# A change to a kernel

A Trainium2 kernel in raw Bass for eight cores. Each change is traced through the code before it is run; then its result is given, and at the end why.

## The inputs

From the reference program:

~~~python
kernel_name = 'mk_decoder_preln_d1_seqx_r4_e43b97'
~~~

The reference program's inputs, by name, type and shape, before any split over the cores:

~~~text
x: float32 [16, 112, 512]
ctx_2048: float32 [16, 375, 512]
mask_BxS2_ik0: int32 [16, 375]
L0_attn_Wq: float32 [512, 512]
L0_attn_Wk: float32 [512, 512]
L0_attn_Wv: float32 [512, 512]
L0_attn_Wo: float32 [512, 512]
L0_attn_Wdown: float32 [32, 32]
L0_attn_Wup: float32 [32, 32]
L0_xattn_Wq: float32 [512, 512]
L0_xattn_bq: float32 [512]
L0_xattn_Wk: float32 [512, 512]
L0_xattn_bk: float32 [512]
L0_xattn_Wv: float32 [512, 512]
L0_xattn_bv: float32 [512]
L0_xattn_Wo: float32 [512, 512]
L0_xattn_bo: float32 [512]
L0_xattn_ln_gamma: float32 [512]
L0_xattn_ln_beta: float32 [512]
L0_xattn_residual_scale: float32 []
L0_ffn_W1: float32 [2048, 512]
L0_ffn_W2: float32 [512, 2048]
L0_ffn_W3: float32 [2048, 512]
~~~

## The kernel

This version passes the check below. Parts that the changes do not touch are left out, as marked.

~~~python
import math
from contextlib import ExitStack
import concourse.bass as bass
from concourse import mybir
F32 = mybir.dt.float32
F32R = mybir.dt.float32r
I32 = mybir.dt.int32
ALU = mybir.AluOpType
ACT = mybir.ActivationFunctionType
AX_X = mybir.AxisListType.X
CORES = 8
B, T, D = 16, 112, 512
NB = B // CORES
S = 375
H, DH = 16, 32
F = 2048
P = 128
KC = D // P
HQ = P // DH
PT = NB * T
QT = HQ * T
KT = 3
KP = S // KT
SE = S + 1
EPS = 1e-5
SCALE = float(DH) ** -0.5
CLIP = 50.0
TOP, BOTTOM = math.exp(CLIP), math.exp(-CLIP)
HC = 256
CHUNKS = F // HC
FT = F // P
HSCALE = float(F) ** -0.5
W2T = 4
# ... lines 34 to 62 stand in the diff
    pe.matmul(out, w[0], m[0], start=start, stop=False)
    pe.matmul(out, w[0], m[1], start=False, stop=False)
# ... lines 65 to 80 stand in the diff
        home = {}
        cursor = [nc.sbuf_base]
        def sb(name, shape, dt=F32):
            home[name] = -(-cursor[0] // 32) * 32
            cursor[0] = home[name] + 4 * math.prod(shape[1:])
            return nc.alloc_sbuf_tensor_at(name, shape, dt, offset=home[name])
        def over(name, first, shape, dt=F32):
            return nc.alloc_sbuf_tensor_at(name, shape, dt, offset=home[first])
        def sem(name):
            return scope.enter_context(nc.semaphore(name))
        s = {n: sem(n) for n in SEMS}
        x_in = [sem(f"x_in_{j}") for j in range(NB)]
        arrived = {(n, h): sem(f"in_{n}_{h}") for n in SPLITS for h in range(2)}
        slots = [[sb(f"slot{n}_{part}", [P, KC * D], F32R) for part in ("hi", "lo")] for n in range(6)]
        raw = [sb(f"raw{n}", [P, KC * D]) for n in range(2)]
        x = sb("x", [T, NB, D])
        xn_rows = sb("xn", [P, NB * D])
# ... lines 98 to 115 stand in the diff
        bq, bk = sb("bq", [P, KC]), sb("bk", [P, KC])
        mask, maskf, bound = sb("mask", [KP, NB * KT], I32), sb("maskf", [KP, NB * KT]), sb("bound", [KP, NB * KT])
        rs, rs2 = sb("rs", [P, 1]), sb("rs2", [P, 1])
        st, mv = sb("st", [T, NB, 6]), sb("mv", [T, NB, 2])
        veps, rstd = sb("veps", [T, NB]), sb("rstd", [T, NB])
        yst, ymv, ysc = sb("yst", [T, NB, 6]), sb("ymv", [T, NB, 2]), sb("ysc", [T, NB, 4])
        mx, bias = sb("mx", [T, KC, HQ]), sb("bias", [T, KC, HQ])
# ... lines 123 to 129 stand in the diff
        e = work[0:T, 1024:1024 + 2 * QT].rearrange("t (b h q) -> t b h q", b=2, h=HQ)
        pt = work[0:T, 1920:1920 + 2 * QT].rearrange("t (b n) -> t b n", b=2)
        oraw = work[:, 2816:2816 + NB * QT].rearrange("p (j n) -> p j n", j=NB)
        e2 = work[0:KP, 0:2 * HQ * QT].rearrange("p (b h n) -> p b h n", b=2, h=HQ)
        rz = cross[:, KC * PT:KC * PT + NB * QT].rearrange("p (b h t) -> p b h t", b=2 * NB, h=2)
        on = cross[:, KC * PT + NB * QT:KC * PT + 2 * NB * QT].rearrange("p (b h t) -> p b h t", b=2 * NB, h=2)
        bo_row, ones_row = work[0:1, 4032:4032 + D], ones[0:1, :]
# ... lines 137 to 145 stand in the diff
        def context(n):
            return [part[:, 0:KC * SE].rearrange("p (c s) -> p c s", c=KC) for part in slots[SLOT[f"ctx{n}"]]]
# ... lines 148 to 154 stand in the diff
        def source(name):
            return {"wv": wv_raw, "ctx0": ctx0_raw}.get(name) if name in ("wv", "ctx0") else raw[STAGED.index(name) % 2][:]
        def halves(name, half):
            if name[:3] == "ctx":
                r = slice(2 * half, 2 * half + 2)
# ... lines 160 to 189 stand in the diff
                    elif name == "xo":
                        src = dram[name].rearrange("(h r) (m n) -> r h m n", h=HQ, m=KC)
                        dst = source(name).rearrange("p (h n) -> p h n", h=HQ)
                        hs_ = slice(2 * half, 2 * half + 2)
                        for mt in range(KC):
                            sp.dma_start(dst[DH * mt:DH * (mt + 1), hs_], src[:, hs_, mt]).then_inc(arrived[name, half], 16)
                        continue
                    else:
                        n = KC * D // 2
                        dst = source(name)[:, half * n:(half + 1) * n]
# ... lines 200 to 206 left out
            for g in range(HQ):
                r = slice(DH * g, DH * g + DH)
                sp.dma_start(down_bd[r, r], dram["wdown_t"]).then_inc(s["diag_in"], 16)
                sp.dma_start(up_bd[r, r], dram["wup"]).then_inc(s["diag_in"], 16)
            load("wv")
            load("ctx0")
            for dst, name in ((bq[:], "bq"), (bk[:], "bk"), (mask[:], "mask")):
# ... lines 214 to 220 stand in the diff
            for name in STAGED[3:]:
                load(name)
                if name == "xo":
                    sp.wait_ge(s["split_lo"], lo_count("ctx0", 1))
                    sp.dma_start(bo_row, dram["bo"]).then_inc(s["bo_in"], 16)
            for j in range(NB):
                sp.wait_ge(s["out_ready"], j + 1)
# ... lines 228 to 230 left out
        def _(pool):
# ... lines 232 to 239 left out
            def normalise(u):
                pool.wait_ge(s["rtotal_done"], u + 1)
                pool.tensor_tensor(e[:, u % 2], e[:, u % 2], rtotal[:, u % 2].unsqueeze(2).to_broadcast([T, HQ, T]),
                                   ALU.mult).then_inc(s["norm_done"], 1)
            def delta_scale(j):
                pool.wait_ge(s["yaggr_done"], j + 1)
                for step, (a, b, op) in enumerate(((ymv[:, j, 1:2], rs2[0:T], ALU.mult), (ysc[:, j, 0:1], eps[0:T, 0:1], ALU.add),
                                                   (ysc[:, j, 1:2], minus_half[0:T, 0:1], ALU.pow), (ysc[:, j, 2:3], rs[0:T], ALU.mult))):
                    if step:
                        pool.wait_ge(s["ysc_step"], 4 * j + step)
# ... lines 250 to 275 stand in the diff
            pool.memset(minus_half[:], -0.5).then_inc(s["consts_done"], 1)
            pool.memset(ones[:], 1.0).then_inc(s["consts_done"], 1)
            pool.wait_ge(s["consts_done"], 3)
            for j in range(NB):
                inverse_deviation(0, (j,))
            for part in bd:
                pool.memset(f32(part[:]), 0.0).then_inc(s["kbd_zeroed"], 1)
            for u in range(UNITS):
                normalise(u)
            inverse_deviation(1, range(NB))
            pool.wait_ge(s["wide_in"], 48)
# ... lines 287 to 318 stand in the diff
                    last = pe.transpose(out[:, c * T:(c + 1) * T], xn[:, j, c * P:(c + 1) * P], ident[0:T, 0:T])
                last.then_inc(s["xt_ready"], 1)
            def project(name, mts, out, ready, staged=False):
                w = weight(name)
                for o, mt in enumerate(mts):
                    for c in range(KC):
                        if staged and o == 0 and c % 2 == 0:
                            split_ready(name, c // 2)
                        last = three_pass(pe, out[:, o * PT:(o + 1) * PT], both(w, slice(None), c, slice(mt * P, (mt + 1) * P)),
                                          both(xt, slice(None), c), c == 0, c == KC - 1)
                last.then_inc(s[ready], 1)
            def rows(name, j, tokens, out, first=True):
                w = weight(name)
                for c in range(KC):
                    last = three_pass(pe, out, both(tokens, slice(None), c, slice(j * T, (j + 1) * T)), both(w, slice(None), c),
                                      first and c == 0, c == KC - 1)
                return last
            def context_keys(n, mt):
                w, ctx, out = weight("xk"), context(n), bank[4 + mt % 2]
                for c in range(KC):
                    last = three_pass(pe, out[:, 0:SE], both(w, slice(None), c, slice(mt * P, (mt + 1) * P)),
# ... lines 340 to 384 left out
            def cross_attend(s_):
                j, kt = s_ // KT, s_ % KT
                for h in range(HQ):
                    out = out_bank(j, h // 2)
                    pe.wait_ge(s["clip_done"], HQ * s_ + h + 1)
                    for sums in range(2):
                        at = (2 * sums + h % 2) * T
                        for mt in range(KC):
                            head = mt * HQ + h
                            w = ones[:, 0:DH] if sums else v2[:, j, kt, head * DH:(head + 1) * DH]
                            last = pe.matmul(out[DH * mt:DH * (mt + 1), at:at + T], w, e2[:, s_ % 2, h, mt * T:(mt + 1) * T],
                                             start=kt == 0 and at == 0, stop=kt == KT - 1, skip_group_check=True)
                last.then_inc(s["cav_ready"], 1)
            def cross_output(j, parts=range(KC)):
# ... lines 399 to 402 left out
                for c in parts:
                    pe.wait_ge(s["cot_lo"], 2 * j + c // 2 + 1)
                    last = three_pass(pe, out, both(xt, slice(None), c, slice(j * T, (j + 1) * T)), both(w, slice(None), c),
# ... lines 406 to 464 stand in the diff
            pe.wait_ge(s["xt_lo_done"], 2)
            project("wk", (0, 1), bank[0], "k_ready", staged=True)
            project("wk", (2, 3), bank[1], "k_ready")
            pe.wait_ge(s["diag_in"], 16 * 2 * HQ)
            pe.matmul(bank[5][:, 0:P], down_bd, down_bd, start=True, stop=True)
            pe.matmul(bank[5][:, P:2 * P], down_bd, up_bd, start=True, stop=True).then_inc(s["folds_ready"], 1)
# ... lines 471 to 539 left out
            for s_ in range(NB * KT):
# ... lines 541 to 543 left out
                if s_ == KT + 1:
                    split_ready("xo")
                    pe.wait_ge(s["bo_in"], 16)
                    cross_output(0)
            cross_attend(NB * KT - 1)
            transpose_x(2, 0, out_bank(0, 1))
# ... lines 550 to 572 stand in the diff
                for half in which:
# ... lines 574 to 583 stand in the diff
                act.activation(xt[0][:, :, j * T:(j + 1) * T], src[:, 0:QT].rearrange("p (c t) -> p c t", c=KC),
                               ACT.Copy).then_inc(s["xt_hi_done"], 1)
            def diagonal_hi(mts, src, done):
                for o, mt in enumerate(mts):
                    for g in range(HQ):
                        r = slice(DH * g, DH * (g + 1))
                        dst, part = bd[0][r, mt, :, g], src[r, o * PT:(o + 1) * PT].rearrange("p (j t) -> p j t", j=NB)
                        last = act.activation(dst, part, ACT.Copy)
# ... lines 592 to 599 left out
            def exp(u):
# ... lines 601 to 605 left out
                for h in range(HQ):
                    last = act.activation(e[:, u % 2, h], bank[u % 4][0:T, h * T:(h + 1) * T], ACT.Exp, bias=bias[:, mt, h:h + 1],
                                          scale=SCALE, accum_out=total[:, u % 2, h:h + 1])
# ... lines 609 to 621 left out
            def cross_exp(s_):
                if s_ >= 2:
                    act.wait_ge(s["cav_ready"], s_ - 1)
                for h in range(HQ):
                    act.wait_ge(s["cs_ready"], HQ * s_ + h + 1)
                    act.activation(e2[:, s_ % 2, h], bank[h][0:KP, 0:QT], ACT.Exp, scale=SCALE).then_inc(s["cexp_done"], 1)
            def cross_out_hi(j):
# ... lines 629 to 656 stand in the diff
            split_hi("wk", (1,))
            split_hi("wq")
            split_hi("wv")
            act.wait_ge(s["kbd_zeroed"], 2)
# ... lines 661 to 663 left out
            for half in range(2):
                act.wait_ge(s["q_ready"], half + 1)
                act.activation(qraw[:, 2 * half:2 * half + 2].rearrange("p c n -> p (c n)"), bank[2 + half][:, 0:2 * PT],
                               ACT.Copy).then_inc(s["qraw_done"], 1)
# ... lines 668 to 674 stand in the diff
            for half in range(2):
                act.wait_ge(s["qf_ready"], half + 1)
                act.activation(xt[0][:, 2 * half:2 * half + 2].rearrange("p c n -> p (c n)"), bank[6 + half][:, 0:2 * PT],
                               ACT.Copy).then_inc(s["q_hi_done"], 1)
            act.wait_ge(s["small_in"], 64)
# ... lines 680 to 707 left out
            for s_ in range(NB * KT):
                cross_exp(s_)
                if s_ == KT:
                    cross_out_hi(0)
                if s_ in CROSS_SPLITS:
# ... lines 713 to 750 stand in the diff
                    dve.bn_stats(st[:, j], x[:, j]).then_inc(s["stats_done"], 1)
                dve.wait_ge(s["stats_done"], n + 1)
                dve.memset(fence[:], 0.0)
                for j in rows_:
                    dve.bn_aggr(mv[:, j], st[:, j]).then_inc(s["aggr_done"], 1)
            def apply(r, rows_, ready):
                dve.wait_ge(s["rstd_done"], ready)
                for j in rows_:
                    dve.tensor_scalar(xn[:, j], x[:, j], mv[:, j, 0:1], rstd[:, j:j + 1], ALU.subtract, ALU.mult).then_inc(s["xn_done"], 1)
            def x_lo(r, j, src):
                dve.wait_ge(s["xt_hi_done"], NB * r + j + 1)
                dve.tensor_tensor(xt[1][:, :, j * T:(j + 1) * T], src[:, 0:QT].rearrange("p (c t) -> p c t", c=KC),
                                  f32(xt[0][:, :, j * T:(j + 1) * T]), ALU.subtract).then_inc(s["xt_lo_done"], 1)
            def diagonal_lo(mts, src, hi_done, done):
                dve.wait_ge(s[hi_done], mts[-1] + 1)
                for o, mt in enumerate(mts):
                    for g in range(HQ):
                        r = slice(DH * g, DH * (g + 1))
                        hi, lo = bd[0][r, mt, :, g], bd[1][r, mt, :, g]
                        part = src[r, o * PT:(o + 1) * PT].rearrange("p (j t) -> p j t", j=NB)
# ... lines 771 to 794 left out
                dve.tensor_tensor(x[:, j], src[0:T, :], x[:, j], ALU.add).then_inc(s["x1_done"], 1)
# ... lines 796 to 807 left out
            def cross_out_lo(j):
                for p in range(2):
                    dve.wait_ge(s["cot_hi"], 2 * j + p + 1)
                    part = slice(2 * p, 2 * p + 2), slice(j * T, (j + 1) * T)
# ... lines 812 to 819 left out
            def delta_gamma(j):
# ... lines 821 to 823 left out
                dve.scalar_tensor_tensor(out=xn[:, j], in0=out_bank(j, 0)[0:T, :], scalar=ymv[:, j, 0:1], in1=gamma,
                                         op0=ALU.subtract, op1=ALU.mult).then_inc(s["yg_done"], 1)
            def add_delta(j):
                dve.wait_ge(s["ysc_step"], 4 * j + 4)
                dve.wait_ge(s["yg_done"], j + 1)
                dve.wait_ge(s["xb_done"], j + 1)
                dve.memset(fence[:], 0.0)
# ... lines 831 to 865 stand in the diff
            for j in range(NB):
                dve.wait_ge(x_in[j], 16)
# ... lines 868 to 876 left out
            dve.wait_ge(s["folds_ready"], 1)
            dve.tensor_copy(fold_q[:], bank[5][:, 0:P]).then_inc(s["folds_done"], 1)
            dve.tensor_copy(fold_v[:], bank[5][:, P:2 * P]).then_inc(s["folds_done"], 1)
            for half in range(2):
# ... lines 881 to 888 stand in the diff
                                  f32(xt[0][:, 2 * half:2 * half + 2].rearrange("p c n -> p (c n)")), ALU.subtract).then_inc(s["q_lo_done"], 1)
            dve.wait_ge(s["small_in"], 64)
# ... lines 891 to 914 left out
            dve.tensor_copy(maskf[:], mask[:]).then_inc(s["mask_step"], 1)
            dve.wait_ge(s["mask_step"], 1)
            dve.tensor_scalar(bound[:], maskf[:], 0.5, TOP, ALU.is_gt, ALU.mult).then_inc(s["mask_step"], 1)
            dve.wait_ge(s["mask_step"], 2)
            dve.tensor_scalar(bound[:], bound[:], BOTTOM, None, ALU.add).then_inc(s["mask_step"], 1)
            dve.tensor_scalar(rs[:], rs[:], 0.0, 0.3, ALU.max, ALU.min).then_inc(s["rs_step"], 1)
            dve.wait_ge(s["rs_step"], 1)
            dve.tensor_tensor(rs2[:], rs[:], rs[:], ALU.mult).then_inc(s["rs_step"], 1)
# ... lines 923 to 935 left out
            dve.wait_ge(s["mask_step"], 3)
            for s_ in range(KT + 1):
                clip(s_)
                if s_ in CROSS_SPLITS:
                    split_lo(*CROSS_SPLITS[s_])
            cross_out(0)
            cross_out_lo(0)
            clip(KT + 1)
            delta_statistics(0)
            clip(KT + 2)
            delta_gamma(0)
            add_delta(0)
            statistics(2, (0,))
            cross_out(1)
# ... lines 950 to 989 stand in the diff
def layouts(i):
    import numpy as np
# ... lines 992 to 995 left out
    def hidden(w):
        return w.T.reshape(KC, P, CHUNKS, HC).transpose(2, 1, 0, 3).reshape(CHUNKS, P, KC * HC)
# ... lines 998 to 1029 left out
    dram = {n[3:]: nc.dram_tensor(n, a.shape, mybir.dt.from_np(a.dtype), kind="ExternalInput").ap() for n, a in cores[0].items()}
# ... lines 1031 to 1034 left out
~~~

## The check

Each version is built for the chip and then run in the instruction-level simulator with its race detector on. The run must end, and the outputs must be finite and agree with the reference within bounds. A version can fail by a data race, a semaphore race, a deadlock, NaN or inf, wrong values, a read of memory that it has not written, or a refusal by the build. The simulator fills memory that was never written with NaN and refuses most reads of bytes that still belong to an earlier tile.

## Change 1, to the kernel above

~~~diff
--- before.py
+++ after.py
@@ -34,29 +34,21 @@
 PIECES = FT // W2T
 UNITS = NB * KC
 TS = 4
-HSLOTS = 6
-GROUP = FT // 2
-FFN_STEPS = [("rows", 0), ("rows", 1), ("turn", 0), ("rows", 2), ("turn", 1), ("had", 0), ("had", 1), ("rows", 3), ("turn", 2),
-             ("had", 2), ("had", 3), ("up", 8), ("turn", 3), ("had", 4), ("had", 5), ("up", 9), ("had", 6), ("had", 7), ("up", 10),
-             ("had", 8), ("up", 11), ("had", 9), ("up", 12), ("had", 10), ("up", 13), ("had", 11), ("up", 14), ("had", 12),
-             ("up", 15), ("had", 13), ("down", 0), ("had", 14), ("down", 1), ("had", 15)] + [("down", n) for n in range(2, FT)]
-HIDDEN_ORDER = [f for step, n in FFN_STEPS for f in ((2 * n, 2 * n + 1) if step == "turn" else (n,) if step == "up" else ())]
-FFN_SPLITS = {("had", 1): "g0", ("had", 3): "g1", ("had", 7): "f6", ("had", 8): "f7", ("had", 12): "g2", ("had", 14): "g3"}
-FFN_SPLITS_LO = {("had", 1): "g0", ("up", 8): "g1", ("up", 10): "f6", ("up", 11): "f7", ("up", 14): "g2", ("down", 0): "g3"}
-FLY_AFTER = {("up", 9): (3, 4), ("up", 11): (7, 4), ("up", 12): (7, 8), ("up", 15): (11, 4)}
-GROUP_AFTER = {("up", 13): 0}
+ITEMS = [(j, c) for block in range(2) for j in range(NB) for c in range(TS * block, TS * block + TS)]
+LEVELS = [(width, j, n) for block in range(2) for j in range(NB)
+          for width, n in ((2, 2 * block), (2, 2 * block + 1), (4, block)) + ((8, 0),) * block]
+QUADS = (0, 2, 1, 3)
 CROSS_SPLITS = {0: ("f1", (0,)), 1: ("f1", (1,)), 2: ("f2", (0,)), 4: ("f2", (1,))}
 SLOT = {"wk": 0, "wq": 1, "wv": 2, "ctx0": 0, "xk": 4, "ctx1": 1, "xv": 5, "wo": 3, "xq": 4, "xo": 0,
-        "f0": 3, "f1": 1, "f2": 5, "f3": 4, "f4": 2, "f5": 0, "g0": 3, "g1": 1, "f6": 5, "f7": 4, "g2": 2, "g3": 0}
+        "f0": 3, "f1": 1, "f2": 5, "f3": 4, "f4": 2, "f5": 0, "f6": 3, "f7": 1, "g0": 5, "g1": 4, "g2": 2, "g3": 0}
 SPLITS = list(SLOT)
 STAGED = [n for n in SPLITS if n not in ("wv", "ctx0")]
-def on_pool(name, half):
-    return name[0] in "fg" and half == 1
 def hi_count(name, half):
     return 2 * SPLITS.index(name) + half + 1
 def lo_count(name, half):
-    done = [(n, h) for n in SPLITS for h in range(2) if on_pool(n, h) == on_pool(name, half)]
-    return done.index((name, half)) + 1
+    return hi_count(name, half)
+def level_count(width, j, n):
+    return 2 * LEVELS.index((width, j, n)) + 2
 def f32(ap):
     return ap.bitcast(F32)
 def three_pass(pe, out, w, m, start, stop):
@@ -65,16 +57,16 @@
     return pe.matmul(out, w[1], m[0], start=False, stop=stop)
 def both(pair, *index):
     return [part[index] for part in pair]
-SEMS = ("zeroed kbd_zeroed consts_done w2_step rows_ready rsilu_done rhf_done turned ident_in diag_in had_in small_in wide_in bo_in "
+SEMS = ("zeroed kbd_zeroed consts_done rows_ready rsilu_done rhf_done turned ht_done odd_done near_step ident_in diag_in had_in small_in wide_in bo_in "
         "stats_done aggr_done veps_done rstd_done xn_done xt_ready xt_hi_done xt_lo_done "
-        "folds_ready folds_done had_done split_hi split_lo pool_lo "
+        "folds_ready folds_done split_hi split_lo "
         "k_ready kbd_hi_done kbd_lo_done q_ready qraw_done qf_ready q_hi_done q_lo_done v_ready v_done "
         "ck_ready ck_done cv_ready cv_done "
         "sc_ready mx_done bias_done exp_done rtotal_done norm_done pt_ready pt_done av_ready oraw_done "
         "of_ready ot_hi_done ot_lo_done y1_ready x1_done "
         "cq_ready q2_done cs_ready clip_done cexp_done cav_ready "
         "rz_done on_done cot_hi cot_lo y2_ready ystats_done yaggr_done ysc_step yg_done xb_done x2_done "
-        "mask_step rs_step gate_ready up_ready silu_done hf_done h_hi_done h_lo_done hd_ready hd_done "
+        "mask_step rs_step hd_ready "
         "fly_step hid_hi_done hid_lo_done y3_ready out_ready out_done").split()
 def build(nc, dram):
     with ExitStack() as scope:
@@ -98,18 +90,16 @@
         xn = xn_rows[0:T, :].rearrange("t (j d) -> t j d", j=NB)
         xt = [sb(f"xt_{part}", [P, KC, PT], F32R) for part in ("hi", "lo")]
         bd = [sb(f"bd_{part}", [P, KC, NB, HQ, T], F32R) for part in ("hi", "lo")]
-        hs = [sb(f"hs_{part}", [P, KC * SE], F32R) for part in ("hi", "lo")]
-        keys = over("keys", "hs_hi", [P, NB * KC * SE])
+        keys = sb("keys", [P, NB * KC * SE])
         cross = over("cross", "bd_hi", [P, KC * PT + 2 * NB * QT])
         k2 = keys[:].rearrange("p (j c s) -> p j c s", j=NB, c=KC)
         q2 = cross[:, 0:KC * PT].rearrange("p (c n) -> p c n", c=KC)
         work = sb("work", [P, 7680])
         ident = sb("ident", [P, P])
-        had = sb("had", [P, P], F32R)
+        had = sb("had", [P, P])
         fold_q, fold_v = sb("fold_q", [P, P]), sb("fold_v", [P, P])
         gamma_beta = sb("gamma_beta", [P, 2 * D])
         gamma, beta = gamma_beta[0:T, 0:D], gamma_beta[0:T, D:2 * D]
-        w2_diff = [gamma_beta[:], xn_rows[:]]
         bv = sb("bv", [KP, D])
         ones = sb("ones", [KP, T])
         eps, minus_half = sb("eps", [P, NB]), sb("minus_half", [P, NB])
@@ -123,7 +113,7 @@
         total, rtotal = sb("total", [T, 2, HQ]), sb("rtotal", [T, 2, HQ])
         fence = sb("fence", [1, 1])
         bank = [scope.enter_context(nc.psum_tensor(f"bank{n}", [P, 512], F32)) for n in range(8)]
-        down_bd, up_bd, had_raw = work[:, 0:P], work[:, P:2 * P], work[:, 2 * P:3 * P]
+        down_bd, up_bd = work[:, 0:P], work[:, P:2 * P]
         ctx0_raw, wv_raw = work[:, 2816:2816 + KC * S], work[:, 4608:4608 + KC * D]
         v = work[0:T, 0:NB * D].rearrange("t (j d) -> t j d", j=NB)
         qraw = work[:, 1024:1024 + KC * PT].rearrange("p (c n) -> p c n", c=KC)
@@ -137,9 +127,8 @@
         v2 = work[0:KP, 4608:4608 + NB * KT * D].rearrange("p (j k d) -> p j k d", j=NB, k=KT)
         fly = [work[:, n * FT * PT:(n + 1) * FT * PT].rearrange("p (f t) -> p f t", f=FT) for n in range(2)]
         gs = work[:, 2 * FT * PT:2 * FT * PT + 2 * HC].rearrange("p (b t) -> p b t", b=2)
-        at = FT * PT - NB * TS * HC
-        rows_h = work[0:T, at:at + NB * TS * HC].rearrange("t (i n) -> t i n", n=HC)
-        hsplit = [part[:, 0:HSLOTS * PT].rearrange("p (b t) -> p b t", b=HSLOTS) for part in hs]
+        rows_h = keys[0:T, 0:4 * HC].rearrange("t (i n) -> t i n", n=HC)
+        ht = keys[:, 4 * HC:4 * HC + 2 * PT].rearrange("p (b n) -> p b n", b=2)
         hid = [part[:].rearrange("p c j h t -> p (c j h t)").rearrange("p (f t) -> p f t", f=FT) for part in bd]
         def weight(name):
             return [part[:].rearrange("p (c d) -> p c d", c=KC) for part in slots[SLOT[name]]]
@@ -148,7 +137,6 @@
         QUERY_BANK = (4, 5, 6, 7)
         def out_bank(j, pair):
             return bank[4 + 2 * j + pair]
-        GATE_BANK, UP_BANK = (2, 3), (0, 1)
         def chunk(c, which):
             n = KC * HC
             return [part[:, which * n:(which + 1) * n].rearrange("p (c d) -> p c d", c=KC) for part in slots[SLOT[f"f{c}"]]]
@@ -160,30 +148,26 @@
                 src = source(name)[:, 0:KC * S].rearrange("p (c s) -> p c s", c=KC)[:, r]
                 return [src] + [part[:, r, 0:S] for part in context(int(name[3]))]
             r = slice(half * KC * D // 2, (half + 1) * KC * D // 2)
-            src = w2_diff[int(name[1]) % 2] if name[0] == "g" and half else source(name)[:, r]
+            src = source(name)[:, r]
             return [src] + [part[:, r] for part in slots[SLOT[name]]]
         def slot_free(eng, name):
             for sem_name, value in {
                     "ctx0": (("k_ready", 2),), "ctx1": (("q_ready", 2),), "xq": (("ck_ready", 8),), "xo": (("cv_ready", 3),),
                     "f0": (("y1_ready", 2),), "f1": (("cv_ready", 6),), "f2": (("cv_ready", 6),), "f3": (("cq_ready", KC),),
-                    "f4": (("x1_done", 1),), "f5": (("y2_ready", 2),), "g0": (("rows_ready", TS + 1),), "g1": (("rows_ready", TS + 2),),
-                    "f6": (("rows_ready", TS + 3),), "f7": (("rows_ready", TS + 4),), "g2": (("up_ready", 2),), "g3": (("up_ready", 4),),
+                    "f4": (("x1_done", 1),), "f5": (("y2_ready", 2),), "f6": (("rows_ready", TS + 1),), "f7": (("rows_ready", TS + 2),),
+                    "g0": (("rows_ready", TS + 3),), "g1": (("rows_ready", TS + 4),),
+                    "g2": (("rows_ready", 3 * TS + 1),), "g3": (("rows_ready", 3 * TS + 2),),
             }.get(name, ()):
                 eng.wait_ge(s[sem_name], value)
-        GROUP_STEPS = 2 * (2 * 2 + 1)
-        def hidden_source(f):
-            return bank[6 + f % 2][:, 0:PT] if f < 2 * TS else fly[1][:, f]
         block = scope.enter_context(nc.Block())
         @block.sync
         def _(sp):
             def load(name):
                 before = STAGED[STAGED.index(name) - 2] if name in STAGED[2:] else None
                 for half in range(2):
-                    if before and before[0] == "g" and half == 1:
-                        sp.wait_ge(s["w2_step"], 2 * int(before[1]) + 2)
-                    elif before:
+                    if before:
                         for h in range(2) if before[:3] == "ctx" or name[:3] == "ctx" else (half,):
-                            sp.wait_ge(s["pool_lo" if on_pool(before, h) else "split_lo"], lo_count(before, h))
+                            sp.wait_ge(s["split_lo"], lo_count(before, h))
                     if name[:3] == "ctx":
                         n = KC * S // 2
                         dst = source(name)[:, half * n:(half + 1) * n]
@@ -214,7 +198,7 @@
                 sp.dma_start(dst, dram[name]).then_inc(s["small_in"], 16)
             sp.dma_start(rs[:], dram["rs"].to_broadcast([P, 1])).then_inc(s["small_in"], 16)
             load("xk")
-            sp.dma_start(had_raw, dram["had"]).then_inc(s["had_in"], 16)
+            sp.dma_start(had[:], dram["had"]).then_inc(s["had_in"], 16)
             sp.dma_start(gamma, dram["gamma"].to_broadcast([T, D])).then_inc(s["wide_in"], 16)
             sp.dma_start(beta, dram["beta"].to_broadcast([T, D])).then_inc(s["wide_in"], 16)
             sp.dma_start(bv[:], dram["bv"].to_broadcast([KP, D])).then_inc(s["wide_in"], 16)
@@ -250,26 +234,6 @@
                     pool.tensor_tensor(ysc[:, j, step:step + 1], a, b, op).then_inc(s["ysc_step"], 1)
             def add_beta(j):
                 pool.tensor_tensor(x[:, j], x[:, j], beta, ALU.add).then_inc(s["xb_done"], 1)
-            def split_lo(name, parts=(0, 1)):
-                pool.wait_ge(s["split_hi"], hi_count(name, 1))
-                n = KC * D // 4
-                r = slice(parts[0] * n, (parts[-1] + 1) * n)
-                src, hi, lo = (a[:, r] for a in halves(name, 1))
-                last = pool.tensor_tensor(lo, src, f32(hi), ALU.subtract)
-                if parts[-1]:
-                    last.then_inc(s["pool_lo"], 1)
-            def w2_stage(p):
-                name = f"g{p}"
-                for half in range(2):
-                    pool.wait_ge(arrived[name, half], 16)
-                if p >= 2:
-                    pool.wait_ge(s["pool_lo"], lo_count(f"g{p - 2}", 1))
-                    pool.wait_ge(s["split_lo"], lo_count(f"g{p - 2}", 0))
-                n = KC * D // 2
-                a, b = source(name)[:, 0:n], source(name)[:, n:2 * n]
-                pool.tensor_tensor(w2_diff[p % 2], a, b, ALU.subtract).then_inc(s["w2_step"], 1)
-                pool.wait_ge(s["w2_step"], 2 * p + 1)
-                pool.tensor_tensor(a, a, b, ALU.add).then_inc(s["w2_step"], 1)
             pool.memset(down_bd, 0.0).then_inc(s["zeroed"], 1)
             pool.memset(up_bd, 0.0).then_inc(s["zeroed"], 1)
             pool.memset(eps[:], EPS).then_inc(s["consts_done"], 1)
@@ -287,32 +251,15 @@
             pool.wait_ge(s["xn_done"], 4)
             for j in range(NB):
                 add_beta(j)
-            split_lo("f0")
-            split_lo("f1")
             delta_scale(0)
             inverse_deviation(2, (0,))
-            split_lo("f2")
             delta_scale(1)
-            split_lo("f3", (0,))
             inverse_deviation(2, (1,))
-            split_lo("f3", (1,))
-            split_lo("f4")
-            split_lo("f5")
-            pool.wait_ge(s["x2_done"], NB)
-            pool.wait_ge(s["xt_ready"], 3 * NB)
-            for p in range(0, PIECES, 2):
-                w2_stage(p)
-                w2_stage(p + 1)
-                split_lo(f"g{p}")
-                split_lo(f"g{p + 1}")
-                if p == 0:
-                    split_lo("f6")
-                    split_lo("f7")
         @block.tensor
         def _(pe):
             def split_ready(name, half=None):
                 for h in range(2) if half is None else (half,):
-                    pe.wait_ge(s["pool_lo" if on_pool(name, h) else "split_lo"], lo_count(name, h))
+                    pe.wait_ge(s["split_lo"], lo_count(name, h))
             def transpose_x(r, j, out):
                 pe.wait_ge(s["xn_done"], NB * r + j + 1)
                 for c in range(KC):
@@ -406,59 +353,38 @@
                                       False, c == KC - 1)
                 if KC - 1 in parts:
                     last.then_inc(s["y2_ready"], 1)
-            def up_rows(j, c):
-                i = TS * j + c
-                if i >= 4:
-                    pe.wait_ge(s["rhf_done"], i - 3)
+            def up_rows(p):
+                j, c = ITEMS[p]
+                if p >= 4:
+                    pe.wait_ge(s["rhf_done"], p - 3)
                 for which in range(2):
                     split_ready(f"f{c}", which)
                     w = chunk(c, which)
                     for kc in range(KC):
-                        last = three_pass(pe, bank[i % 4][0:T, which * HC:(which + 1) * HC], both(xt, slice(None), kc, slice(j * T, (j + 1) * T)),
+                        last = three_pass(pe, bank[p % 4][0:T, which * HC:(which + 1) * HC], both(xt, slice(None), kc, slice(j * T, (j + 1) * T)),
                                           both(w, slice(None), kc), kc == 0, kc == KC - 1)
                 last.then_inc(s["rows_ready"], 1)
-            def turn(c):
+            def turn(p):
+                pe.wait_ge(s["rhf_done"], p + 1)
+                if p >= 2:
+                    pe.wait_ge(s["near_step"], 2 * (p - 1))
                 for t in range(2):
-                    f = 2 * c + t
-                    if f >= 2:
-                        pe.wait_ge(s["h_lo_done"], HIDDEN_ORDER.index(f - 2) + 1)
-                    for j in range(NB):
-                        pe.wait_ge(s["rhf_done"], TS * j + c + 1)
-                        last = pe.transpose(bank[6 + f % 2][:, j * T:(j + 1) * T], rows_h[:, TS * j + c, t * P:(t + 1) * P], ident[0:T, 0:T])
-                    last.then_inc(s["turned"], 1)
-            def up(f):
-                c, t, n = f // 2, f % 2, f - 2 * TS
-                for which, (ready, read) in enumerate((("gate_ready", "silu_done"), ("up_ready", "hf_done"))):
-                    out = GATE_BANK[f % 2] if which == 0 else UP_BANK[f % 2]
-                    if n >= 2:
-                        pe.wait_ge(s[read], n - 1)
-                    else:
-                        pe.wait_ge(s["rhf_done"], (2 * TS - 1 + n, 2 * TS - 3 + n)[which])
-                    if t == 0:
-                        split_ready(f"f{c}", which)
-                    w = chunk(c, which)
-                    for kc in range(KC):
-                        last = three_pass(pe, bank[out][:, 0:PT], both(w, slice(None), kc, slice(t * P, (t + 1) * P)),
-                                          both(xt, slice(None), kc), kc == 0, kc == KC - 1)
-                    last.then_inc(s[ready], 1)
-            def hadamard(f):
-                pe.wait_ge(s["h_lo_done"], HIDDEN_ORDER.index(f) + 1)
-                if f >= 2:
-                    pe.wait_ge(s["hd_done"], f - 1)
-                out = bank[4 + f % 2][:, 0:PT]
-                pe.matmul(out, had[:], hsplit[0][:, f % HSLOTS], start=True, stop=False)
-                pe.matmul(out, had[:], hsplit[1][:, f % HSLOTS], start=False, stop=True).then_inc(s["hd_ready"], 1)
-            def down(f):
-                pe.wait_ge(s["hid_lo_done"], f // 2 + 1)
-                group, t = f // GROUP, f % GROUP
-                name = f"g{t // 2}"
-                split_ready(name, group)
-                at = group * 2 * D + t % 2 * D
-                for j in range(NB):
+                    last = pe.transpose(bank[4 + p % 2][:, t * T:(t + 1) * T], rows_h[:, p % 4, t * P:(t + 1) * P], ident[0:T, 0:T])
+                last.then_inc(s["turned"], 1)
+            def hadamard(p):
+                pe.wait_ge(s["ht_done"], p + 1)
+                pe.matmul(bank[4 + p % 2][:, PT:2 * PT], had[:], ht[:, p % 2], start=True, stop=True).then_inc(s["hd_ready"], 1)
+            def down(j, quad):
+                pe.wait_ge(s["hid_lo_done"], KC * j + QUADS.index(quad) + 1)
+                for f in range(4 * quad, 4 * quad + 4):
+                    group, t = f // 8, f % 8
+                    name = f"g{t // 2}"
+                    split_ready(name, group)
+                    at = group * 2 * D + t % 2 * D
                     last = three_pass(pe, bank[6 + j][0:T, :], both(hid, slice(None), f, slice(j * T, (j + 1) * T)),
                                       [part[:, at:at + D] for part in slots[SLOT[name]]], f == 0, f == FT - 1)
-                    if f == FT - 1:
-                        last.then_inc(s["y3_ready"], 1)
+                if quad == QUADS[-1]:
+                    last.then_inc(s["y3_ready"], 1)
             pe.wait_ge(s["ident_in"], 16)
             for j in range(NB):
                 transpose_x(0, j, bank[6 + j])
@@ -550,23 +476,27 @@
             cross_output(1)
             pe.wait_ge(s["cexp_done"], HQ * NB * KT)
             pe.wait_ge(s["xt_lo_done"], 5)
-            for c in range(TS):
-                up_rows(0, c)
-                if c == TS - 2:
+            pe.wait_ge(s["had_in"], 16)
+            for p in range(len(ITEMS)):
+                if p == TS:
+                    pe.wait_ge(s["xt_lo_done"], 6)
+                up_rows(p)
+                if p >= 1:
+                    turn(p - 1)
+                if p >= 2:
+                    hadamard(p - 2)
+                if p == TS - 2:
                     transpose_x(2, 1, out_bank(1, 1))
-            pe.wait_ge(s["xt_lo_done"], 6)
-            pe.wait_ge(s["had_done"], 1)
-            for step, n in FFN_STEPS:
-                if step == "rows":
-                    up_rows(1, n)
-                elif step == "turn":
-                    turn(n)
-                elif step == "up":
-                    up(n)
-                elif step == "had":
-                    hadamard(n)
-                else:
-                    down(n)
+            last = len(ITEMS) - 1
+            down(0, QUADS[0])
+            turn(last)
+            hadamard(last - 1)
+            down(0, QUADS[1])
+            hadamard(last)
+            down(0, QUADS[2])
+            down(0, QUADS[3])
+            for quad in QUADS:
+                down(1, quad)
         @block.scalar
         def _(act):
             def split_hi(name, which=(0, 1)):
@@ -574,10 +504,7 @@
                     if half == 0:
                         slot_free(act, name)
                     src, hi, _ = halves(name, half)
-                    if name[0] == "g":
-                        act.wait_ge(s["w2_step"], 2 * int(name[1]) + 2)
-                    else:
-                        act.wait_ge(arrived[name, half], 16 * KC if name == "xo" else 16)
+                    act.wait_ge(arrived[name, half], 16 * KC if name == "xo" else 16)
                     act.activation(hi, src, ACT.Copy).then_inc(s["split_hi"], 1)
             def x_hi(r, j, src):
                 act.wait_ge(s["xt_ready"], NB * r + j + 1)
@@ -629,28 +556,25 @@
                 for p in range(2):
                     act.wait_ge(s["on_done"], 2 * j + p + 1)
                     act.activation(xt[0][:, 2 * p:2 * p + 2, j * T:(j + 1) * T], on[:, 2 * j + p], ACT.Copy).then_inc(s["cot_hi"], 1)
-            def rows_gate(i):
-                act.wait_ge(s["rows_ready"], i + 1)
-                if i >= 2:
-                    act.wait_ge(s["rhf_done"], i - 1)
-                act.activation(gs[0:T, i % 2], bank[i % 4][0:T, 0:HC], ACT.Silu).then_inc(s["rsilu_done"], 1)
-            def gate(f):
-                n = f - 2 * TS
-                act.wait_ge(s["gate_ready"], n + 1)
-                act.wait_ge(s["hf_done"], n - 1) if n >= 2 else act.wait_ge(s["rhf_done"], 2 * TS - 1 + n)
-                act.activation(gs[:, f % 2, 0:PT], bank[GATE_BANK[f % 2]][:, 0:PT], ACT.Silu).then_inc(s["silu_done"], 1)
-            def h_hi(f):
-                act.wait_ge(s["turned"], f + 1) if f < 2 * TS else act.wait_ge(s["hf_done"], f - 2 * TS + 1)
-                if f >= HSLOTS:
-                    act.wait_ge(s["hd_ready"], f - HSLOTS + 1)
-                act.activation(hsplit[0][:, f % HSLOTS], hidden_source(f), ACT.Copy).then_inc(s["h_hi_done"], 1)
-            def transformed(f):
-                act.wait_ge(s["hd_ready"], f + 1)
-                act.activation(fly[0][:, f], bank[4 + f % 2][:, 0:PT], ACT.Copy, scale=HSCALE).then_inc(s["hd_done"], 1)
-            def hidden_hi(group):
-                act.wait_ge(s["fly_step"], GROUP_STEPS * (group + 1))
-                for f in range(group * GROUP, (group + 1) * GROUP, 2):
-                    act.activation(hid[0][:, f:f + 2], fly[1][:, f:f + 2], ACT.Copy).then_inc(s["hid_hi_done"], 1)
+            def rows_gate(p):
+                act.wait_ge(s["rows_ready"], p + 1)
+                if p >= 2:
+                    act.wait_ge(s["rhf_done"], p - 1)
+                act.activation(gs[0:T, p % 2], bank[p % 4][0:T, 0:HC], ACT.Silu).then_inc(s["rsilu_done"], 1)
+            def turned(p):
+                act.wait_ge(s["turned"], p + 1)
+                if p >= 2:
+                    act.wait_ge(s["hd_ready"], p - 1)
+                act.activation(ht[:, p % 2], bank[4 + p % 2][:, 0:PT], ACT.Copy).then_inc(s["ht_done"], 1)
+            def odd(p):
+                j, c = ITEMS[p]
+                act.wait_ge(s["hd_ready"], p + 1)
+                act.activation(fly[1][:, 2 * c + 1, j * T:(j + 1) * T], bank[4 + p % 2][:, PT + T:2 * PT], ACT.Copy).then_inc(s["odd_done"], 1)
+            def hidden_hi(j):
+                act.wait_ge(s["fly_step"], level_count(8, j, 0))
+                for quad in QUADS:
+                    part = slice(4 * quad, 4 * quad + 4), slice(j * T, (j + 1) * T)
+                    act.activation(hid[0][:, part[0], part[1]], fly[1][:, part[0], part[1]], ACT.Copy).then_inc(s["hid_hi_done"], 1)
             split_hi("wk", (0,))
             for j in range(NB):
                 x_hi(0, j, bank[6 + j])
@@ -668,7 +592,6 @@
             split_hi("ctx0")
             split_hi("xk")
             act.wait_ge(s["folds_done"], 2)
-            act.wait_ge(s["had_done"], 1)
             for j in range(NB):
                 act.wait_ge(s["v_ready"], j + 1)
                 act.activation(v[:, j], bank[4 + j][0:T, :], ACT.Copy).then_inc(s["v_done"], 1)
@@ -713,38 +636,30 @@
                     split_hi(*CROSS_SPLITS[s_])
             x_hi(2, 0, out_bank(0, 1))
             cross_out_hi(1)
-            split_hi("f3")
-            for c in range(TS):
-                rows_gate(c)
-                if c == 0:
-                    split_hi("f4")
-                if c == TS - 2:
+            splits = {0: "f3", 1: "f4", 3: "f5", 5: "f6", 6: "f7", 9: "g0", 10: "g1", 14: "g2", 15: "g3"}
+            for p in range(len(ITEMS)):
+                rows_gate(p)
+                if p >= 1:
+                    turned(p - 1)
+                if p >= 2:
+                    odd(p - 2)
+                if p == 2:
                     x_hi(2, 1, out_bank(1, 1))
-            split_hi("f5")
-            for step, n in FFN_STEPS:
-                if step == "rows":
-                    rows_gate(TS + n)
-                elif step == "turn":
-                    h_hi(2 * n)
-                    h_hi(2 * n + 1)
-                elif step == "had":
-                    transformed(n)
-                elif step == "up":
-                    gate(n)
-                    h_hi(n)
-                if (step, n) in FFN_SPLITS:
-                    split_hi(FFN_SPLITS[step, n])
-                if (step, n) in GROUP_AFTER:
-                    hidden_hi(GROUP_AFTER[step, n])
+                if p == 14:
+                    hidden_hi(0)
+                if p in splits:
+                    split_hi(splits[p])
+            odd(len(ITEMS) - 2)
+            turned(len(ITEMS) - 1)
+            odd(len(ITEMS) - 1)
             hidden_hi(1)
         @block.vector
         def _(dve):
             def split_lo(name, which=(0, 1)):
                 for half in which:
-                    if not on_pool(name, half):
-                        src, hi, lo = halves(name, half)
-                        dve.wait_ge(s["split_hi"], hi_count(name, half))
-                        dve.tensor_tensor(lo, src, f32(hi), ALU.subtract).then_inc(s["split_lo"], 1)
+                    src, hi, lo = halves(name, half)
+                    dve.wait_ge(s["split_hi"], hi_count(name, half))
+                    dve.tensor_tensor(lo, src, f32(hi), ALU.subtract).then_inc(s["split_lo"], 1)
             def statistics(r, rows_):
                 for j in rows_:
                     n = NB * r + j
@@ -831,35 +746,34 @@
                 dve.scalar_tensor_tensor(out=x[:, j], in0=xn[:, j], scalar=ysc[:, j, 3:4], in1=x[:, j],
                                          op0=ALU.mult, op1=ALU.add).then_inc(s["x2_done"], 1)
                 dve.wait_ge(s["x2_done"], j + 1)
-            def rows_hidden(i):
-                dve.wait_ge(s["rsilu_done"], i + 1)
-                dve.tensor_tensor(rows_h[:, i], gs[0:T, i % 2], bank[i % 4][0:T, HC:2 * HC], ALU.mult).then_inc(s["rhf_done"], 1)
-            def hidden(f):
-                n = f - 2 * TS
-                dve.wait_ge(s["silu_done"], n + 1)
-                dve.wait_ge(s["up_ready"], n + 1)
-                dve.tensor_tensor(fly[1][:, f], gs[:, f % 2, 0:PT], bank[UP_BANK[f % 2]][:, 0:PT], ALU.mult).then_inc(s["hf_done"], 1)
-            def h_lo(f):
-                dve.wait_ge(s["h_hi_done"], HIDDEN_ORDER.index(f) + 1)
-                dve.tensor_tensor(hsplit[1][:, f % HSLOTS], hidden_source(f), f32(hsplit[0][:, f % HSLOTS]), ALU.subtract).then_inc(s["h_lo_done"], 1)
-            steps = [0]
-            def butterfly(a, first, count, stride):
-                src, dst = (fly[n][:, first:first + count].rearrange("p (g two s) t -> p g two (s t)", two=2, s=stride) for n in (a, 1 - a))
-                dve.wait_ge(s["fly_step"], steps[0]) if steps[0] else None
-                dve.tensor_tensor(dst[:, :, 0], src[:, :, 0], src[:, :, 1], ALU.add).then_inc(s["fly_step"], 1)
-                dve.tensor_tensor(dst[:, :, 1], src[:, :, 0], src[:, :, 1], ALU.subtract).then_inc(s["fly_step"], 1)
-                steps[0] += 2
-            def butterflies(f, count):
-                if count == 4:
-                    dve.wait_ge(s["hd_done"], f + 1)
-                    butterfly(0, f - 3, 4, 1)
-                    butterfly(1, f - 3, 4, 2)
-                else:
-                    butterfly(0, f - 7, 8, 4)
-            def hidden_lo(group):
-                for f in range(group * GROUP, (group + 1) * GROUP, 2):
-                    dve.wait_ge(s["hid_hi_done"], f // 2 + 1)
-                    dve.tensor_tensor(hid[1][:, f:f + 2], fly[1][:, f:f + 2], f32(hid[0][:, f:f + 2]), ALU.subtract).then_inc(s["hid_lo_done"], 1)
+            def rows_hidden(p):
+                dve.wait_ge(s["rsilu_done"], p + 1)
+                if p >= 4:
+                    dve.wait_ge(s["turned"], p - 3)
+                dve.scalar_tensor_tensor(out=rows_h[:, p % 4], in0=bank[p % 4][0:T, HC:2 * HC], scalar=HSCALE, in1=gs[0:T, p % 2],
+                                         op0=ALU.mult, op1=ALU.mult).then_inc(s["rhf_done"], 1)
+            def near(p):
+                j, c = ITEMS[p]
+                a, b = bank[4 + p % 2][:, PT:PT + T], fly[1][:, 2 * c + 1, j * T:(j + 1) * T]
+                dve.wait_ge(s["odd_done"], p + 1)
+                dve.tensor_tensor(fly[0][:, 2 * c, j * T:(j + 1) * T], a, b, ALU.add).then_inc(s["near_step"], 1)
+                dve.tensor_tensor(fly[0][:, 2 * c + 1, j * T:(j + 1) * T], a, b, ALU.subtract).then_inc(s["near_step"], 1)
+            def level(width, j, n):
+                before = LEVELS.index((width, j, n))
+                f = slice(2 * width * n, 2 * width * (n + 1))
+                src, dst = (fly[i][:, f, j * T:(j + 1) * T].rearrange("p (two s) t -> p two s t", two=2) for i in ((0, 1) if width != 4 else (1, 0)))
+                if width == 2:
+                    dve.wait_ge(s["near_step"], 2 * ITEMS.index((j, 2 * n + 1)) + 2)
+                if before:
+                    dve.wait_ge(s["fly_step"], 2 * before)
+                dve.tensor_tensor(dst[:, 0], src[:, 0], src[:, 1], ALU.add).then_inc(s["fly_step"], 1)
+                dve.tensor_tensor(dst[:, 1], src[:, 0], src[:, 1], ALU.subtract).then_inc(s["fly_step"], 1)
+            def hidden_lo(j):
+                for i, quad in enumerate(QUADS):
+                    part = slice(4 * quad, 4 * quad + 4), slice(j * T, (j + 1) * T)
+                    dve.wait_ge(s["hid_hi_done"], KC * j + i + 1)
+                    dve.tensor_tensor(hid[1][:, part[0], part[1]], fly[1][:, part[0], part[1]], f32(hid[0][:, part[0], part[1]]),
+                                      ALU.subtract).then_inc(s["hid_lo_done"], 1)
             def add_ffn(j):
                 dve.wait_ge(s["y3_ready"], j + 1)
                 dve.tensor_tensor(x[:, j], bank[6 + j][0:T, :], x[:, j], ALU.add).then_inc(s["out_ready"], 1)
@@ -881,8 +795,6 @@
                 diagonal_lo((2 * half, 2 * half + 1), bank[half], "kbd_hi_done", "kbd_lo_done")
             split_lo("ctx0")
             split_lo("xk")
-            dve.wait_ge(s["had_in"], 16)
-            dve.tensor_copy(had[:], had_raw).then_inc(s["had_done"], 1)
             for half in range(2):
                 dve.wait_ge(s["q_hi_done"], half + 1)
                 dve.tensor_tensor(xt[1][:, 2 * half:2 * half + 2].rearrange("p c n -> p (c n)"), bank[6 + half][:, 0:2 * PT],
@@ -950,40 +862,39 @@
             apply(2, (0,), 4)
             x_lo(2, 0, out_bank(0, 1))
             cross_out_lo(1)
+            rows_hidden(0)
             split_lo("f3")
             delta_statistics(1)
             delta_gamma(1)
             add_delta(1)
             statistics(2, (1,))
-            rows_hidden(0)
+            rows_hidden(1)
             apply(2, (1,), 5)
-            rows_hidden(1)
             split_lo("f4")
-            rows_hidden(2)
-            x_lo(2, 1, out_bank(1, 1))
-            rows_hidden(TS - 1)
-            split_lo("f5")
-            late = []
-            for step, n in FFN_STEPS:
-                if step == "rows":
-                    rows_hidden(TS + n)
-                elif step == "turn":
-                    for f in late + [2 * n, 2 * n + 1]:
-                        h_lo(f)
-                    late = []
-                elif step == "up":
-                    hidden(n)
-                    for f in late + [n] * (n == FT - 1):
-                        h_lo(f)
-                    late = [n]
-                if (step, n) in FFN_SPLITS_LO:
-                    split_lo(FFN_SPLITS_LO[step, n])
-                if (step, n) in FLY_AFTER:
-                    butterflies(*FLY_AFTER[step, n])
-                if (step, n) in GROUP_AFTER:
-                    hidden_lo(GROUP_AFTER[step, n])
-            butterflies(FT - 1, 4)
-            butterflies(FT - 1, 8)
+            splits = {3: "f5", 5: "f6", 6: "f7", 9: "g0", 10: "g1"}
+            def flies(p):
+                near(p)
+                j, c = ITEMS[p]
+                if c % 2:
+                    level(2, j, c // 2)
+                if c % 4 == 3:
+                    level(4, j, c // 4)
+                if c == CHUNKS - 1:
+                    level(8, j, 0)
+            for p in range(2, len(ITEMS)):
+                rows_hidden(p)
+                if p == 2:
+                    x_lo(2, 1, out_bank(1, 1))
+                flies(p - 2)
+                if p in splits:
+                    split_lo(splits[p])
+                if p == 14:
+                    hidden_lo(0)
+                    split_lo("g2", (0,))
+            split_lo("g2", (1,))
+            split_lo("g3")
+            flies(len(ITEMS) - 2)
+            flies(len(ITEMS) - 1)
             hidden_lo(1)
             for j in range(NB):
                 add_ffn(j)
~~~

### Trace

1. Inventory, in diff order.
- Constants: `FFN_STEPS`, `on_pool` and the other FFN tables go. `ITEMS` (16 pairs of j and chunk), `LEVELS` and `QUADS` come. `lo_count` becomes `hi_count`. `SLOT` is reordered (f6, f7 before g0).
- Semaphores: `pool_lo`, `w2_step`, `h_hi_done` and others go. `ht_done`, `odd_done`, `near_step` come.
- Buffers: `hs` goes, `keys` gets its own space, `had` becomes F32, and `rows_h` and `ht` lie in `keys`.
- `halves`, `slot_free`, SP `load`: no pool half, and every wait in `load` uses `split_lo`.
- Pool: `split_lo` and `w2_stage` are removed, with all their calls.
- PE: `up_rows`, `turn`, `hadamard` by p, `down` by j and quad. Banks 0-3 hold rows, 4-5 turn and hadamard, 6-7 y3.
- ACT: `rows_gate`, `turned`, `odd`, `hidden_hi`, and a `splits` table.
- DVE: `split_lo` does both halves; `near`, `level`, `hidden_lo`; a new tail.

2. Banks 4 and 5. `turn(p)` writes columns 0:224 and `hadamard(p)` 224:448 of one bank. Does PE write while ACT or DVE reads? `hadamard(p)` waits `ht_done >= p+1`, after ACT's copy. `near(p)` waits `odd_done >= p+1`, so DVE reads after ACT. `turn(p)` waits `near_step >= 2*(p-1)`: for p=2 that is 2, both halves of `near(0)`. For p=15 it is 28, all of `near(13)`. `turn(1)` enters bank 5, read by `x_lo(2, 0)`; `pe.wait_ge(s["xt_lo_done"], 5)` closes that.

3. Banks 0-3. `up_rows(4)` waits `rhf_done >= 1`, and `rows_hidden(0)` itself follows `rsilu_done`. ACT and DVE reads are therefore in sequence before the rewrite.

4. `rows_h` and `ht`. `rows_hidden(p)` reuses slot p%4 after `turned >= p-3`, that is `turn(p-4)`. `turned(p)` on ACT rewrites `ht` slot p%2 after `hd_ready >= p-1`, which is `hadamard(p-2)`. Both lie over the cross keys, but PE has issued its score matmuls before any row matmul, and matmuls complete in program order. Extent: 1024 + 448 = 1472 of 3000 columns.

5. Butterflies. Width 2 goes from fly 0 to 1, width 4 from 1 to 0, width 8 from 0 to 1. `level(2, 0, 0)` waits `near_step >= 4`, and later levels wait `fly_step >= 2*before`. The DVE calling order for p=1, 3, 5, 7 matches `LEVELS`: (2,0,0), (2,0,1), (4,0,0), (2,1,0), (2,1,1), (4,1,0). `hidden_hi(0)` waits for `LEVELS` index 10, value 22, reached by `flies(11)` at DVE p=13, before its p=14 `hidden_lo(0)`. This chain is consistent.

6. Operands. `scalar_tensor_tensor` takes one PSUM tensor, one SBUF tensor and an immediate. `near` takes one PSUM input. The `had` matmul has F32 on both sides, as the fold matmuls do. Space: 12032 bytes of `hs` go, 12000 of `keys` come.

7. Removed Pool splits. Pool formerly made the low half 1 of every f and g tile. Which DVE call now makes each? New `lo_count(name, half)` is `2 * SPLITS.index(name) + half + 1`, so every half in `SPLITS` must increment `split_lo` once. f3 and f4 are in the tail, f5, f6, f7, g0, g1 in `splits`, and g2 is split as (0,) at p=14, then (1,); g3 gets both. The f0 call stands in unprinted lines.

8. f1 and f2 come through `CROSS_SPLITS = {0: ("f1", (0,)), 1: ("f1", (1,)), 2: ("f2", (0,)), 4: ("f2", (1,))}`. The DVE loop is `for s_ in range(KT + 1)`, with KT = 3: s_ = 0, 1, 2, 3. Key 4 is never reached there. Following lines are `cross_out(0)`, `cross_out_lo(0)`, `clip(KT + 1)`, `delta_statistics(0)`, `clip(KT + 2)`, `delta_gamma(0)`, `add_delta(0)`, `statistics(2, (0,))`, `cross_out(1)`, then the diff's tail. Counting from line 936, these fill through 949 with no gap, and no `split_lo("f2", (1,))` appears. ACT's loop runs to NB*KT = 6 and does make the high half at s_=4. Could an earlier hidden DVE line make the low half? It would wait for `split_hi` at ACT s_=4, which needs `cross_exp(4)`, hence clips that DVE issues only later; such a call would itself hang. Bodies of `clip` and `cross_out` are unprinted, but they take a step or row index and are helpers of other work.

9. Effect. From f2 half 1 on, `split_lo` is one short. f2 is index 12 of `SPLITS` (wk, wq, wv, ctx0, xk, ctx1, xv, wo, xq, xo, f0, f1, f2), so half 1 asks 26. `up_rows(2)` passes when f3's half 0 adds the 26th increment, and reads low bytes of slot 5 left by `xv`: finite, already written, and ordered.

10. Does the shortfall stop something sooner? Every later half-1 wait before g3's is met by the next tile's half 0. `up_rows(3)` waits for f4 half 0, split after `rows_hidden(1)`. `up_rows(8)` needs f5 half 0 (DVE p=3), `up_rows(9)` f6 half 0 (p=5), `up_rows(10)` f7 half 0 (p=6), `up_rows(11)` g0 half 0 (p=9). g0's slot wait on ACT is for `rows_ready` 7, and it comes behind `rows_gate(9)`, which waits for `rows_ready` 10. SP's g3 half-1 load waits for g1's half 1 count, met by g2 half 0 at p=14. All these proceed, and the waits move later, so they open no race.

11. The end. `SPLITS` has 22 names, so `split_lo` can reach 43. `down(0, 3)` at f=14 has group 1, t=6, name g3, and runs `split_ready("g3", 1)`, asking `2*21+1+1` = 44. Nothing remains on DVE that increments it: `add_ffn(0)` waits for `y3_ready`, which PE posts only after that quad. SP waits for `out_ready`. All three stop.

12. Weighing. The stale f2 half would spoil values, but the run cannot end to be compared. The missing 44th increment is certain on every schedule and gives a hang. The only reserve is an unseen helper that could hold the missing split. Forecast: deadlock.

Verdict before the run: it deadlocks (chance of passing: 4 in 100).

### Result

The version deadlocked.

~~~text
DeadlockException: Deadlock detected!
simulate(): machine quiescent with 19 timeline(s) still parked — deadlock:
  Core 0: PE is stuck at I-1804 (Matmult, kernel.py:55): split_lo (Sem127) is 43 and must be >= 44. Everything found on this core that adds to it has run; DVE I-2813 (TensorTensor, kernel.py:662) is the last in program order.
  Core 0: DVE is stuck at I-2839 (TensorTensor, kernel.py:779): y3_ready (Sem180) is 0 and must be >= 1. PE I-1810 (Matmult, kernel.py:57) would add 1, but comes 5 instructions after I-1804,
~~~

## Trying a fix

Steps 8 and 11 found this: `split_lo` stops at 43 and PE asks 44, so DVE's `y3_ready` wait starves. The message confirms exactly one missing increment, f2's half 1. The repair must make that low half after `clip(KT + 1)`, before `split_lo("f3")`, keeping the counts in `SPLITS` order.

~~~diff
--- before.py
+++ after.py
@@ -854,4 +854,5 @@
             cross_out_lo(0)
             clip(KT + 1)
+            split_lo("f2", (1,))
             delta_statistics(0)
             clip(KT + 2)
~~~

The added call waits for `split_hi` 26, which ACT posts right after `cross_exp(4)`; the clip before it likely already waits for that exp, so no cycle forms. Increment 26 now belongs to f2, and g3's half 1 brings 44. Slot 5 is free, since ACT waited for `cv_ready` 6 before the high half 0. The remaining risk is a fault in the new feed-forward tail, such as a race or wrong values, that the hang hid; the trace found that tail consistent. Chance of passing: 90 in 100.

The patched version passed the check.

The pass confirms that the one missing low half was the fault and that the longer tail runs; the patched version was not run on a chip. The patch cures: DVE now computes f2's half 1 as well as counting it. It takes back no part of the change. The call could also stand just before `split_lo("f3")`. That `clip(4)` waits for the exp was a guess at left-out lines, marked as likely. The message gives only the count, 43 against 44; that the missing half is that of f2 comes from the code, and the patched run bears it out. That the call must stand after `clip(KT + 1)` is more than the printed lines show: ACT's `cross_exp(4)` waits for `cav_ready` 3, which needs only the clips up to `clip(2)`, and its `cs_ready` wait rests on left-out lines.

## Why change 1 failed

The new `lo_count` returns `2 * SPLITS.index(name) + half + 1`, one running count for all halves, so every half of every name must post once from DVE. That rule comes from the code.

Before the change, half 1 of f2 was made by Pool's `split_lo("f2")`, and `lo_count` counted the two engines apart, so DVE's loop could stop short of key 4 without harm.

A chip would hang too: the Trainium skill's page on debugging hangs lists an unsatisfiable semaphore wait as a cause (not run).

The trace in hindsight. Steps 7, 8, 9 and 11 decided it, and they hold. Four side numbers are false, and none of them bears on the verdict. In step 5, `(8, 0, 0)` is index 9 of `LEVELS`, so `hidden_hi(0)` waits for 20, not for index 10 and 22; 20 is what `flies(11)` reaches, whereas 22 would come only with `flies(13)` at DVE p=15, after `hidden_lo(0)`. In steps 4 and 6, `keys` has `NB * KC * SE` = 3008 columns, not 3000, which is 12032 bytes, not 12000, and equals what `hs` gave up. Step 10's claim that intermediate waits are met one tile late agrees with PE reaching the final stage. The result settles step 8's reserve about the unprinted helper bodies, and step 7's about the unprinted f0 call: only one increment was missing. The stale low half in step 9 was never compared, because the run did not end; the patched version does not have it.

To carry over. When work moves from one engine to another and a semaphore becomes a running count over all items, list each item's increment on the new engine by running its loop bounds against the table's keys, and compare the total with the last wait.
